# A change to a kernel

A Trainium2 kernel in Tile for eight cores. Each change is traced through the code before it is run; then its result is given, and at the end why.

## The inputs

From the reference program:

~~~python
kernel_name = 'mk_pixart_resid_d1_seqx_r4_3f8715'
~~~

The reference program's inputs, by name, type and shape, before any split over the cores:

~~~text
x: bfloat16 [16, 128, 256]
ctx_1024: bfloat16 [16, 128, 256]
condB_tau: bfloat16 [16]
fside_BxS2_0: bfloat16 [16, 128]
L0_xcond_Wq: bfloat16 [256, 256]
L0_xcond_bq: bfloat16 [256]
L0_xcond_Wk: bfloat16 [256, 256]
L0_xcond_bk: bfloat16 [256]
L0_xcond_Wv: bfloat16 [256, 256]
L0_xcond_bv: bfloat16 [256]
L0_xcond_Wo: bfloat16 [256, 256]
L0_xcond_bo: bfloat16 [256]
L0_ffn_W1: bfloat16 [8, 256, 1024]
L0_ffn_b1: bfloat16 [8, 1024]
L0_ffn_W2: bfloat16 [8, 1024, 256]
L0_ffn_b2: bfloat16 [8, 256]
L0_ffn_Wr: bfloat16 [256, 8]
L0_ffn_br: bfloat16 [8]
~~~

## The kernel

This version passes the check below.

~~~python
import concourse.bass as bass
from concourse import mybir
from concourse.masks import make_identity
BF = mybir.dt.bfloat16
F32 = mybir.dt.float32
AF = mybir.ActivationFunctionType
OP = mybir.AluOpType
AX = mybir.AxisListType
def input_shard_spec():
    c = ("core_a", "core_b", "hbm")
    return {
        "x": (c, None, None),
        "ctx_1024": (c, None, None),
        "condB_tau": (c,),
        "fside_BxS2_0": (c, None),
    }
def kernel(tc, ins, outs):
    nc = tc.nc
    out = outs[0]
    x_d, ctx_d = ins["x"], ins["ctx_1024"]
    with (
        tc.sbuf_pool(name="const", bufs=1) as cp,
        tc.sbuf_pool(name="work", bufs=2) as wp,
        tc.tile_pool(name="ps", bufs=8, space=bass.MemoryType.PSUM) as pp,
    ):
        def psum(shape, dt=F32):
            return pp.tile(shape, dt, name="ps", tag="ps")
        ctx = cp.tile([128, 2, 256], BF, name="ctx")
        x = cp.tile([128, 2, 256], BF, name="x")
        nc.sync.dma_start(out=ctx[:], in_=ctx_d[:, :, :].rearrange("b s d -> s b d"))
        nc.scalar.dma_start(out=x[:], in_=x_d[:, :, :].rearrange("b s d -> s b d"))
        W = {}
        for n, eng in (("k", nc.sync), ("q", nc.scalar), ("v", nc.sync), ("o", nc.scalar)):
            W[n] = cp.tile([128, 2, 256], BF, name="W" + n)
            eng.dma_start(out=W[n][:], in_=ins["L0_xcond_W" + n][:, :].rearrange("(t p) i -> p t i", p=128))
        tau = cp.tile([128, 2], BF, name="tau")
        nc.gpsimd.dma_start(out=tau[:], in_=ins["condB_tau"][:].unsqueeze(0).broadcast_to([128, 2]))
        ident = cp.tile([128, 128], BF, name="ident")
        make_identity(nc, ident[:])
        ones1 = cp.tile([1, 128], BF, name="ones1")
        nc.vector.memset(ones1[:], 1.0)
        aq_l = cp.tile([2, 16, 32], BF, name="aq_l")
        ak_l = cp.tile([2, 16, 32], BF, name="ak_l")
        aq_r = cp.tile([2, 2, 128], BF, name="aq_r")
        ak_r = cp.tile([2, 2, 128], BF, name="ak_r")
        for t in (aq_l, ak_l):
            nc.vector.memset(t[:], 0.0)
            nc.vector.memset(t[:, :, 16:17], 1.0)
            nc.vector.memset(t[0:1, :, 16:17], 0.0)
        nc.vector.memset(ak_l[0:1, :, 17:18], -1.0)
        nc.vector.memset(aq_r[:], 4.0)
        nc.vector.memset(ak_r[:], 4.0)
        nc.gpsimd.dma_start(out=aq_l[0:1, :, 0:16], in_=ins["L0_xcond_bq"][:].rearrange("(o h c) -> o h c", o=1, c=16))
        nc.gpsimd.dma_start(out=ak_l[0:1, :, 0:16], in_=ins["L0_xcond_bk"][:].rearrange("(o h c) -> o h c", o=1, c=16))
        nc.gpsimd.dma_start(out=ak_r[1:2], in_=ins["fside_BxS2_0"][:, :].unsqueeze(0))
        nc.vector.tensor_copy(aq_r[0:1], tau[0:1, :].unsqueeze(2).broadcast_to([1, 2, 128]))
        nc.vector.tensor_scalar(aq_r[:], aq_r[:], 0.25, None, OP.mult)
        nc.vector.tensor_scalar(ak_r[:], ak_r[:], 0.25, None, OP.mult)
        bv = cp.tile([1, 256], BF, name="bv")
        bo = cp.tile([1, 256], BF, name="bo")
        nc.gpsimd.dma_start(out=bv[:], in_=ins["L0_xcond_bv"][:].unsqueeze(0))
        nc.gpsimd.dma_start(out=bo[:], in_=ins["L0_xcond_bo"][:].unsqueeze(0))
        b1r = cp.tile([64, 128], BF, name="b1r")
        nc.gpsimd.dma_start(out=b1r[:], in_=ins["L0_ffn_b1"][:, :].rearrange("e (j p) -> (e j) p", p=128))
        b2 = cp.tile([8, 256], BF, name="b2")
        nc.gpsimd.dma_start(out=b2[:], in_=ins["L0_ffn_b2"][:, :])
        wr = cp.tile([128, 2, 8], BF, name="wr")
        nc.gpsimd.dma_start(out=wr[:], in_=ins["L0_ffn_Wr"][:, :].rearrange("(t p) e -> p t e", p=128))
        br = cp.tile([1, 8], BF, name="br")
        nc.gpsimd.dma_start(out=br[:], in_=ins["L0_ffn_br"][:].unsqueeze(0))
        w1, w2 = [], []
        for e in range(8):
            a = cp.tile([128, 2, 1024], BF, name=f"w1_{e}")
            nc.sync.dma_start(out=a[:], in_=ins["L0_ffn_W1"][e].rearrange("(k p) n -> p k n", p=128))
            w1.append(a)
            b = cp.tile([128, 8, 256], BF, name=f"w2_{e}")
            nc.sync.dma_start(out=b[:], in_=ins["L0_ffn_W2"][e].rearrange("(j p) d -> p j d", p=128))
            w2.append(b)
        mhalf = cp.tile([128, 2], F32, name="mhalf")
        nc.vector.memset(mhalf[:], -0.5)
        def stats(src, b, mv):
            st = wp.tile([128, 6], F32, name="st")
            nc.vector.bn_stats(st[:], src)
            nc.vector.bn_aggr(mv[:, b, :], st[:])
        def rstd_of(mv, rs):
            nc.vector.tensor_scalar(rs[:], mv[:, :, 1], 1e-5, None, OP.add)
            nc.gpsimd.tensor_tensor(rs[:], rs[:], mhalf[:], OP.pow)
        mv1 = cp.tile([128, 2, 2], F32, name="mv1")
        rs1 = cp.tile([128, 2], F32, name="rs1")
        for b in range(2):
            stats(x[:, b, :], b, mv1)
        rstd_of(mv1, rs1)
        rt1 = cp.tile([128, 2], F32, name="rt1")
        nc.vector.scalar_tensor_tensor(rt1[:], rs1[:], 0.25, tau[:], OP.mult, OP.mult)
        xs = cp.tile([128, 2, 256], BF, name="xs")
        for b in range(2):
            nc.vector.tensor_scalar(xs[:, b, :], x[:, b, :], mv1[:, b, 0:1], rt1[:, b : b + 1], OP.subtract, OP.mult)
        def transp(src, dst_fn, eng):
            ps = psum([128, 2, 256], BF)
            for kt in range(2):
                for t in range(2):
                    nc.tensor.transpose(ps[:, kt, t * 128 : (t + 1) * 128], src[:, t, kt * 128 : (kt + 1) * 128], ident[:])
            dst_fn(ps)
        wkT = cp.tile([128, 2, 16, 32], BF, name="wkT")
        wqT = cp.tile([128, 2, 16, 32], BF, name="wqT")
        nc.gpsimd.memset(wkT[:], 0.0)
        nc.gpsimd.memset(wqT[:], 0.0)
        wvT = cp.tile([128, 2, 256], BF, name="wvT")
        woT = cp.tile([128, 2, 256], BF, name="woT")
        ctxT = cp.tile([128, 2, 256], BF, name="ctxT")
        xsT = cp.tile([128, 2, 256], BF, name="xsT")
        def padcopy(dst, eng):
            def f(ps):
                for kt in range(2):
                    eng(out=dst[:, kt, :, 0:16], in_=ps[:, kt, :].rearrange("p (h c) -> p h c", c=16))
            return f
        vcopy = nc.vector.tensor_copy
        acopy = nc.scalar.copy
        transp(ctx, lambda ps: acopy(out=ctxT[:], in_=ps[:]), None)
        transp(W["k"], padcopy(wkT, acopy), None)
        transp(W["q"], padcopy(wqT, acopy), None)
        transp(xs, lambda ps: vcopy(out=xsT[:], in_=ps[:]), None)
        transp(W["v"], lambda ps: acopy(out=wvT[:], in_=ps[:]), None)
        transp(W["o"], lambda ps: acopy(out=woT[:], in_=ps[:]), None)
        qt = cp.tile([128, 4, 256], BF, name="qt")
        kt_ = cp.tile([128, 4, 256], BF, name="kt")
        for dst, wT, src, al, ar, cpy in ((kt_, wkT, ctxT, ak_l, ak_r, vcopy), (qt, wqT, xsT, aq_l, aq_r, acopy)):
            for o2 in range(2):
                ps = psum([128, 2, 256])
                for o in range(2):
                    ot = o2 * 2 + o
                    sl = slice(ot * 4, ot * 4 + 4)
                    nc.tensor.matmul(ps[:, o, :], lhsT=al[:, sl, :], rhs=ar[:], start=True, stop=False)
                    for k in range(2):
                        nc.tensor.matmul(ps[:, o, :], lhsT=wT[:, k, sl, :], rhs=src[:, k, :], start=False, stop=(k == 1))
                cpy(out=dst[:, o2 * 2 : o2 * 2 + 2, :], in_=ps[:])
        va = cp.tile([128, 2, 16, 17], BF, name="va")
        nc.gpsimd.memset(va[:, :, :, 16:17], 1.0)
        for b in range(2):
            ps = psum([128, 16, 16])
            nc.tensor.matmul(ps[:], lhsT=ones1[:], rhs=bv[:], start=True, stop=False)
            for k in range(2):
                nc.tensor.matmul(ps[:], lhsT=ctxT[:, k, b * 128 : b * 128 + 128], rhs=wvT[:, k, :], start=False, stop=(k == 1))
            vcopy(out=va[:, b, :, 0:16], in_=ps[:])
        x2 = cp.tile([128, 2, 256], F32, name="x2")
        msp = cp.tile([128, 2, 4, 4, 32], BF, name="msp")
        nc.gpsimd.memset(msp[:], 0.0)
        for b in range(2):
            tb = slice(b * 128, b * 128 + 128)
            pa = psum([128, 4, 128])
            nc.tensor.matmul(pa[:], lhsT=ident[:], rhs=qt[:, :, tb], start=True, stop=False, skip_group_check=True)
            for j in range(4):
                ps = psum([128, 4, 128])
                r = slice(32 * j, 32 * j + 32)
                for ot in range(4):
                    nc.tensor.matmul(ps[:, ot, :], lhsT=qt[r, ot, tb], rhs=kt_[r, ot, tb], start=True, stop=True)
                with nc.allow_low_precision(reason="row max in bf16"):
                    nc.vector.tensor_reduce(out=msp[:, b, :, j, 17], in_=ps[:], axis=AX.X, op=OP.max)
            for ot in range(4):
                nc.tensor.matmul(pa[:, ot, :], lhsT=msp[:, b, ot], rhs=ident[:], start=False, stop=True, skip_group_check=True)
            qa = wp.tile([128, 4, 128], BF, name="qa")
            acopy(out=qa[:], in_=pa[:])
            po = psum([128, 16, 17])
            for j in range(4):
                ps = psum([128, 4, 128])
                r = slice(32 * j, 32 * j + 32)
                for ot in range(4):
                    nc.tensor.matmul(ps[:, ot, :], lhsT=kt_[r, ot, tb], rhs=qa[r, ot, :], start=True, stop=True)
                pt = wp.tile([128, 4, 128], BF, name="pt", bufs=4)
                nc.scalar.activation(pt[:], ps[:], AF.Exp)
                for ot in range(4):
                    h = ot * 4 + j
                    nc.tensor.matmul(po[:, h, :], lhsT=pt[:, ot, :], rhs=va[:, b, h, :], start=True, stop=True)
            rec = wp.tile([128, 16], F32, name="rec")
            nc.vector.reciprocal(rec[:], po[:, :, 16])
            at = wp.tile([128, 16, 16], BF, name="at")
            nc.vector.tensor_tensor(at[:], po[:, :, 0:16], rec[:].unsqueeze(2).broadcast_to([128, 16, 16]), OP.mult)
            pt_ = psum([128, 2, 128], BF)
            for k in range(2):
                nc.tensor.transpose(pt_[:, k, :], at[:].rearrange("p h c -> p (h c)")[:, k * 128 : k * 128 + 128], ident[:])
            atT = wp.tile([128, 2, 128], BF, name="atT")
            vcopy(out=atT[:], in_=pt_[:])
            pr = psum([128, 256])
            nc.tensor.matmul(pr[:], lhsT=ones1[:], rhs=bo[:], start=True, stop=False)
            for k in range(2):
                nc.tensor.matmul(pr[:], lhsT=atT[:, k, :], rhs=woT[:, k, :], start=False, stop=(k == 1))
            nc.vector.tensor_tensor(x2[:, b, :], pr[:], x[:, b, :], OP.add)
        mv2 = cp.tile([128, 2, 2], F32, name="mv2")
        rs2 = cp.tile([128, 2], F32, name="rs2")
        for b in range(2):
            stats(x2[:, b, :], b, mv2)
        rstd_of(mv2, rs2)
        xl = cp.tile([128, 2, 256], BF, name="xl")
        for b in range(2):
            nc.vector.tensor_scalar(xl[:, b, :], x2[:, b, :], mv2[:, b, 0:1], rs2[:, b : b + 1], OP.subtract, OP.mult)
        xlT = cp.tile([128, 2, 256], BF, name="xlT")
        transp(xl, lambda ps: vcopy(out=xlT[:], in_=ps[:]), None)
        wgt = cp.tile([128, 2, 8], F32, name="wgt")
        wT = cp.tile([8, 256], BF, name="wT")
        wb = cp.tile([128, 2, 8], BF, name="wb")
        for b in range(2):
            pl = psum([128, 8])
            nc.tensor.matmul(pl[:], lhsT=ones1[:], rhs=br[:], start=True, stop=False)
            for k in range(2):
                nc.tensor.matmul(pl[:], lhsT=xlT[:, k, b * 128 : b * 128 + 128], rhs=wr[:, k, :], start=False, stop=(k == 1))
            mx = wp.tile([128, 8], F32, name="mx")
            nc.vector.max(mx[:], pl[:])
            nm = wp.tile([128, 1], F32, name="nm")
            nc.vector.tensor_scalar(nm[:], mx[:, 0:1], -1.0, None, OP.mult)
            ex = wp.tile([128, 8], F32, name="ex")
            nc.scalar.activation(ex[:], pl[:], AF.Exp, bias=nm[:])
            em = wp.tile([128, 8], F32, name="em")
            nc.vector.scalar_tensor_tensor(em[:], pl[:], mx[:, 1:2], ex[:], OP.is_ge, OP.mult)
            sm = wp.tile([128, 1], F32, name="sm")
            nc.vector.reduce_sum(sm[:], em[:], axis=AX.X)
            nc.vector.reciprocal(sm[:], sm[:])
            nc.vector.tensor_scalar(wgt[:, b, :], em[:], sm[:], None, OP.mult)
            vcopy(out=wb[:, b, :], in_=wgt[:, b, :])
        pw = psum([8, 256], BF)
        for b in range(2):
            nc.tensor.transpose(pw[:, b * 128 : b * 128 + 128], wb[:, b, :], ident[:])
        vcopy(out=wT[:], in_=pw[:])
        pb = psum([128, 64], BF)
        nc.tensor.transpose(pb[:], b1r[:], ident[0:64, 0:64])
        b1T = cp.tile([128, 64], F32, name="b1T")
        vcopy(out=b1T[:], in_=pb[:])
        acc = cp.tile([128, 2, 256], F32, name="acc")
        for b in range(2):
            pc = psum([128, 256])
            nc.tensor.matmul(pc[:], lhsT=wT[:, b * 128 : b * 128 + 128], rhs=b2[:], start=True, stop=True)
            nc.vector.tensor_tensor(acc[:, b, :], pc[:], x2[:, b, :], OP.add)
        ob = cp.tile([128, 2, 256], BF, name="ob")
        for e in range(8):
            h = wp.tile([128, 8, 256], BF, name="h")
            for j2 in range(4):
                ps = psum([128, 2, 256])
                for jj in range(2):
                    j = j2 * 2 + jj
                    for k in range(2):
                        nc.tensor.matmul(ps[:, jj, :], lhsT=w1[e][:, k, j * 128 : j * 128 + 128], rhs=xlT[:, k, :], start=(k == 0), stop=(k == 1))
                    nc.scalar.activation(h[:, j, :], ps[:, jj, :], AF.Gelu_apprx_tanh, bias=b1T[:, e * 8 + j : e * 8 + j + 1])
            for b in range(2):
                py = psum([128, 256])
                for j in range(8):
                    nc.tensor.matmul(py[:], lhsT=h[:, j, b * 128 : b * 128 + 128], rhs=w2[e][:, j, :], start=(j == 0), stop=(j == 7))
                dst = ob if e == 7 else acc
                nc.vector.scalar_tensor_tensor(dst[:, b, :], py[:], wgt[:, b, e : e + 1], acc[:, b, :], OP.mult, OP.add)
        every = cp.tile([128, 8, 512], BF, name="every")
        with tc.collective(replica_groups=[list(range(8))], shared_outs=[every[:]], sems=1) as cc:
            (recv,) = cc.sems
            inc = cc.remote_dma_broadcast_einops(every[:], ob[:].rearrange("p b d -> p (b d)"), remote_sem=recv, repeat="R p f -> S p R f")
            cc.wait_inc(recv, 16, acquire=[every[:]])
        nc.sync.dma_start(
            out=out[:, :, :].rearrange("(r b) s d -> s r b d", b=2),
            in_=every[:].rearrange("p r (b d) -> p r b d", b=2),
        )
~~~

## The check

Each version is built for the chip and then run in the instruction-level simulator with its race detector on. The run must end, and the outputs must be finite and agree with the reference within bounds. A version can fail by a data race, a semaphore race, a deadlock, NaN or inf, wrong values, a read of memory that it has not written, or a refusal by the build. The simulator fills memory that was never written with NaN and refuses most reads of bytes that still belong to an earlier tile. Tile gives a tile its slot at its first write; tiles of one tag take their slots in the order in which the code first writes them, while other ready work may be reordered; a deadlock over slots is found when the kernel is built.

## Change 1, to the kernel above

~~~diff
--- before.py
+++ after.py
@@ -3,6 +3,8 @@
 from concourse.masks import make_identity
 BF = mybir.dt.bfloat16
 F32 = mybir.dt.float32
+I32 = mybir.dt.int32
+F16 = mybir.dt.float16
 AF = mybir.ActivationFunctionType
 OP = mybir.AluOpType
 AX = mybir.AxisListType
@@ -60,14 +62,25 @@
         bo = cp.tile([1, 256], BF, name="bo")
         nc.gpsimd.dma_start(out=bv[:], in_=ins["L0_xcond_bv"][:].unsqueeze(0))
         nc.gpsimd.dma_start(out=bo[:], in_=ins["L0_xcond_bo"][:].unsqueeze(0))
-        b1r = cp.tile([64, 128], BF, name="b1r")
-        nc.gpsimd.dma_start(out=b1r[:], in_=ins["L0_ffn_b1"][:, :].rearrange("e (j p) -> (e j) p", p=128))
+        b1r = cp.tile([128, 128], BF, name="b1r")
+        nc.vector.memset(b1r[64:128], 0.0)
+        nc.gpsimd.dma_start(out=b1r[0:64], in_=ins["L0_ffn_b1"][:, :].rearrange("e (j p) -> (e j) p", p=128))
         b2 = cp.tile([8, 256], BF, name="b2")
         nc.gpsimd.dma_start(out=b2[:], in_=ins["L0_ffn_b2"][:, :])
         wr = cp.tile([128, 2, 8], BF, name="wr")
         nc.gpsimd.dma_start(out=wr[:], in_=ins["L0_ffn_Wr"][:, :].rearrange("(t p) e -> p t e", p=128))
-        br = cp.tile([1, 8], BF, name="br")
-        nc.gpsimd.dma_start(out=br[:], in_=ins["L0_ffn_br"][:].unsqueeze(0))
+        brb = cp.tile([128, 8], BF, name="brb")
+        nc.gpsimd.dma_start(out=brb[:], in_=ins["L0_ffn_br"][:].unsqueeze(0).broadcast_to([128, 8]))
+        ones = cp.tile([128, 128], BF, name="ones")
+        nc.vector.memset(ones[:], 1.0)
+        tri = cp.tile([128, 128], BF, name="tri")
+        nc.gpsimd.affine_select(out=tri[:], in_=ones[:], pattern=[[1, 128]], compare_op=OP.is_ge, fill=0.0, base=0, channel_multiplier=-1)
+        iota8 = cp.tile([128, 8], F32, name="iota8")
+        nc.gpsimd.iota(iota8[:], pattern=[[1, 8]], base=0, channel_multiplier=0, allow_small_or_imprecise_dtypes=True)
+        iota256 = cp.tile([128, 256], BF, name="iota256")
+        nc.gpsimd.iota(iota256[:], pattern=[[1, 256]], base=1, channel_multiplier=0, allow_small_or_imprecise_dtypes=True)
+        iota512 = cp.tile([128, 512], F16, name="iota512")
+        nc.gpsimd.iota(iota512[:], pattern=[[1, 512]], base=1, channel_multiplier=0, allow_small_or_imprecise_dtypes=True)
         w1, w2 = [], []
         for e in range(8):
             a = cp.tile([128, 2, 1024], BF, name=f"w1_{e}")
@@ -142,7 +155,20 @@
             for k in range(2):
                 nc.tensor.matmul(ps[:], lhsT=ctxT[:, k, b * 128 : b * 128 + 128], rhs=wvT[:, k, :], start=False, stop=(k == 1))
             vcopy(out=va[:, b, :, 0:16], in_=ps[:])
+        wrc = cp.tile([128, 2, 8], F32, name="wrc")
+        o256 = cp.tile([128, 128], BF, name="o256")
+        nc.vector.memset(o256[:], 1.0 / 256.0)
+        pm = psum([128, 8])
+        for k in range(2):
+            nc.tensor.matmul(pm[:], lhsT=o256[:], rhs=wr[:, k, :], start=(k == 0), stop=(k == 1))
+        nc.vector.tensor_tensor(wrc[:], wr[:], pm[:].unsqueeze(1).broadcast_to([128, 2, 8]), OP.subtract)
+        b2T = cp.tile([128, 2, 8], F32, name="b2T")
+        pb = psum([128, 2, 8], BF)
+        for k in range(2):
+            nc.tensor.transpose(pb[:, k, :], b2[:, k * 128 : k * 128 + 128], ident[0:8, 0:8])
+        vcopy(out=b2T[:], in_=pb[:])
         x2 = cp.tile([128, 2, 256], F32, name="x2")
+        x2T = cp.tile([128, 2, 2, 128], F32, name="x2T")
         msp = cp.tile([128, 2, 4, 4, 32], BF, name="msp")
         nc.gpsimd.memset(msp[:], 0.0)
         for b in range(2):
@@ -185,6 +211,14 @@
             for k in range(2):
                 nc.tensor.matmul(pr[:], lhsT=atT[:, k, :], rhs=woT[:, k, :], start=False, stop=(k == 1))
             nc.vector.tensor_tensor(x2[:, b, :], pr[:], x[:, b, :], OP.add)
+            px2 = psum([128, 2, 128])
+            for d in range(2):
+                ds_ = slice(d * 128, d * 128 + 128)
+                nc.tensor.matmul(px2[:, d, :], lhsT=bo[:, ds_], rhs=ones1[:], start=True, stop=False)
+                nc.tensor.matmul(px2[:, d, :], lhsT=x[:, b, ds_], rhs=ident[:], start=False, stop=False)
+                for k in range(2):
+                    nc.tensor.matmul(px2[:, d, :], lhsT=woT[:, k, ds_], rhs=atT[:, k, :], start=False, stop=(k == 1))
+            acopy(out=x2T[:, b], in_=px2[:])
         mv2 = cp.tile([128, 2, 2], F32, name="mv2")
         rs2 = cp.tile([128, 2], F32, name="rs2")
         for b in range(2):
@@ -193,58 +227,137 @@
         xl = cp.tile([128, 2, 256], BF, name="xl")
         for b in range(2):
             nc.vector.tensor_scalar(xl[:, b, :], x2[:, b, :], mv2[:, b, 0:1], rs2[:, b : b + 1], OP.subtract, OP.mult)
-        xlT = cp.tile([128, 2, 256], BF, name="xlT")
-        transp(xl, lambda ps: vcopy(out=xlT[:], in_=ps[:]), None)
-        wgt = cp.tile([128, 2, 8], F32, name="wgt")
-        wT = cp.tile([8, 256], BF, name="wT")
-        wb = cp.tile([128, 2, 8], BF, name="wb")
+        lg = cp.tile([128, 2, 8], F32, name="lg")
+        mx = cp.tile([128, 2, 8], F32, name="mx")
+        ix = cp.tile([128, 2, 8], mybir.dt.uint32, name="ix")
         for b in range(2):
             pl = psum([128, 8])
-            nc.tensor.matmul(pl[:], lhsT=ones1[:], rhs=br[:], start=True, stop=False)
-            for k in range(2):
-                nc.tensor.matmul(pl[:], lhsT=xlT[:, k, b * 128 : b * 128 + 128], rhs=wr[:, k, :], start=False, stop=(k == 1))
-            mx = wp.tile([128, 8], F32, name="mx")
-            nc.vector.max(mx[:], pl[:])
-            nm = wp.tile([128, 1], F32, name="nm")
-            nc.vector.tensor_scalar(nm[:], mx[:, 0:1], -1.0, None, OP.mult)
-            ex = wp.tile([128, 8], F32, name="ex")
-            nc.scalar.activation(ex[:], pl[:], AF.Exp, bias=nm[:])
-            em = wp.tile([128, 8], F32, name="em")
-            nc.vector.scalar_tensor_tensor(em[:], pl[:], mx[:, 1:2], ex[:], OP.is_ge, OP.mult)
-            sm = wp.tile([128, 1], F32, name="sm")
-            nc.vector.reduce_sum(sm[:], em[:], axis=AX.X)
-            nc.vector.reciprocal(sm[:], sm[:])
-            nc.vector.tensor_scalar(wgt[:, b, :], em[:], sm[:], None, OP.mult)
-            vcopy(out=wb[:, b, :], in_=wgt[:, b, :])
-        pw = psum([8, 256], BF)
-        for b in range(2):
-            nc.tensor.transpose(pw[:, b * 128 : b * 128 + 128], wb[:, b, :], ident[:])
-        vcopy(out=wT[:], in_=pw[:])
-        pb = psum([128, 64], BF)
-        nc.tensor.transpose(pb[:], b1r[:], ident[0:64, 0:64])
-        b1T = cp.tile([128, 64], F32, name="b1T")
-        vcopy(out=b1T[:], in_=pb[:])
-        acc = cp.tile([128, 2, 256], F32, name="acc")
-        for b in range(2):
-            pc = psum([128, 256])
-            nc.tensor.matmul(pc[:], lhsT=wT[:, b * 128 : b * 128 + 128], rhs=b2[:], start=True, stop=True)
-            nc.vector.tensor_tensor(acc[:, b, :], pc[:], x2[:, b, :], OP.add)
-        ob = cp.tile([128, 2, 256], BF, name="ob")
+            for k in range(2):
+                nc.tensor.matmul(pl[:], lhsT=x2T[:, b, k, :], rhs=wrc[:, k, :], start=(k == 0), stop=(k == 1))
+            nc.vector.scalar_tensor_tensor(lg[:, b, :], pl[:], rs2[:, b : b + 1], brb[:], OP.mult, OP.add)
+            nc.vector.max(mx[:, b, :], lg[:, b, :])
+            nc.vector.max_index(ix[:, b, :], mx[:, b, :], lg[:, b, :])
+        ixf = cp.tile([128, 2, 2], F32, name="ixf")
+        vcopy(out=ixf[:], in_=ix[:, :, 0:2])
+        hot = cp.tile([128, 2, 2, 2, 8], BF, name="hot")
+        io_b = iota8[:].unsqueeze(1).unsqueeze(1).broadcast_to([128, 2, 2, 8])
+        ix_b = ixf[:].unsqueeze(3).broadcast_to([128, 2, 2, 8])
+        nc.vector.tensor_tensor(hot[:, :, :, 0, :], io_b, ix_b, OP.is_equal)
+        nc.vector.tensor_tensor(hot[:, :, :, 1, :], io_b, ix_b, OP.is_gt)
+        hs = cp.tile([128, 2, 2, 8], BF, name="hs")
+        nc.vector.tensor_tensor(hs[:], hot[:, :, 0], hot[:, :, 1], OP.add)
+        pc = psum([128, 4, 16])
+        hs2 = hs[:].rearrange("p b g e -> p b (g e)")
+        nc.tensor.matmul(pc[:, 2, :], lhsT=ones[:], rhs=hs2[:, 0], start=True, stop=False)
+        nc.tensor.matmul(pc[:, 2, :], lhsT=ones[:], rhs=hs2[:, 1], start=False, stop=True)
+        nc.tensor.matmul(pc[:, 0, :], lhsT=tri[:], rhs=hs2[:, 0], start=True, stop=True)
+        nc.tensor.matmul(pc[:, 1, :], lhsT=tri[:], rhs=hs2[:, 1], start=True, stop=False)
+        nc.tensor.matmul(pc[:, 1, :], lhsT=ones[:], rhs=hs2[:, 0], start=False, stop=True)
+        ci = cp.tile([1, 16], I32, name="ci")
+        nc.vector.tensor_scalar(ci[:, 0:8], pc[0:1, 2, 0:8], 1.0, None, OP.max)
+        vcopy(out=ci[:, 8:16], in_=pc[0:1, 2, 8:16])
+        ET = mybir.EngineType
+        _, cnt = nc.values_load_multi_w_load_instructions(
+            ci[0:1, 0:8], engines=[ET.PE, ET.Activation, ET.DVE], min_val=1, max_val=256,
+            skip_runtime_bounds_check_because="counts of 256 tokens")
+        _, off = nc.values_load_multi_w_load_instructions(
+            ci[0:1, 8:16], engines=[ET.DVE], min_val=0, max_val=512,
+            skip_runtime_bounds_check_because="prefix sums of counts of 256 tokens, two experts each")
+        posm = cp.tile([128, 2, 8], F32, name="posm")
+        nc.vector.tensor_tensor(posm[:], pc[:, 0:2, 0:8], hs[:, :, 0, :], OP.mult)
+        pg_ = cp.tile([128, 8, 2, 256], BF, name="pgm")
         for e in range(8):
+            for b in range(2):
+                nc.vector.tensor_scalar(pg_[:, e, b, :], iota256[:], posm[:, b, e : e + 1], None, OP.is_equal)
+        offs = cp.tile([128, 8], F32, name="offs")
+        vcopy(out=offs[:], in_=pc[:, 2, 8:16])
+        cpos = cp.tile([128, 2, 8], F32, name="cpos")
+        nc.vector.tensor_tensor(cpos[:], pc[:, 0:2, 0:8], offs[:].unsqueeze(1).broadcast_to([128, 2, 8]), OP.add)
+        sp4 = cp.tile([128, 2, 2, 8], F32, name="sp4")
+        nc.vector.tensor_tensor(sp4[:], hot[:, :, :, 0, :], cpos[:].unsqueeze(2).broadcast_to([128, 2, 2, 8]), OP.mult)
+        sp = cp.tile([128, 2, 2], F32, name="sp")
+        nc.vector.tensor_reduce(out=sp[:], in_=sp4[:], axis=AX.X, op=OP.add)
+        wts = cp.tile([128, 2, 2], F32, name="wts")
+        dd = cp.tile([128, 2], F32, name="dd")
+        nc.vector.tensor_tensor(dd[:], mx[:, :, 1], mx[:, :, 0], OP.subtract)
+        ex = cp.tile([128, 2], F32, name="ex")
+        nc.scalar.activation(ex[:], dd[:], AF.Exp)
+        nc.vector.tensor_scalar(dd[:], ex[:], 1.0, None, OP.add)
+        nc.vector.reciprocal(wts[:, :, 0], dd[:])
+        nc.vector.tensor_tensor(wts[:, :, 1], ex[:], wts[:, :, 0], OP.mult)
+        pw = cp.tile([128, 2, 512], BF, name="pw")
+        for b in range(2):
+            pa_ = wp.tile([128, 512], BF, name="pwa")
+            pb_ = wp.tile([128, 512], BF, name="pwb")
+            nc.vector.tensor_scalar(pa_[:], iota512[:], sp[:, b, 0:1], wts[:, b, 0:1], OP.is_equal, OP.mult)
+            nc.vector.tensor_scalar(pb_[:], iota512[:], sp[:, b, 1:2], wts[:, b, 1:2], OP.is_equal, OP.mult)
+            nc.vector.tensor_tensor(pw[:, b, :], pa_[:], pb_[:], OP.add)
+        def shapes(eng, full):
+            r1 = [eng.shape_register(3 * e) for e in range(8)]
+            rb = [eng.shape_register(3 * e + 1) for e in range(8)]
+            r2 = [eng.shape_register(3 * e + 2) for e in range(8)]
+            for e in range(8):
+                if full:
+                    eng.move_shape(
+                        [r1[e], rb[e], r2[e]],
+                        [[(1, cnt[e])], [(0, cnt[e]), (1, 2)], [(1, cnt[e]), (256, 2)]])
+                else:
+                    eng.move_shape([r2[e]], [[(1, cnt[e]), (256, 2)]])
+            return r1, rb, r2
+        t1, tb_, t2 = shapes(nc.tensor, True)
+        _, _, a2 = shapes(nc.scalar, False)
+        _, _, v2 = shapes(nc.vector, False)
+        ys = cp.tile([128, 2, 768], BF, name="ys")
+        for e in range(8):
+            def n1(ap):
+                return ap.shape_from_register(t1[e])
+            px = psum([128, 2, 256])
+            for k in range(2):
+                for b in range(2):
+                    nc.tensor.matmul(n1(px[:, k, :]), lhsT=xl[:, b, k * 128 : k * 128 + 128], rhs=n1(pg_[:, e, b, :]), start=(b == 0), stop=(b == 1))
+            xg = wp.tile([128, 2, 256], BF, name="xg")
+            nc.vector.tensor_copy(out=xg[:].shape_from_register(v2[e]), in_=px[:].shape_from_register(v2[e]))
             h = wp.tile([128, 8, 256], BF, name="h")
             for j2 in range(4):
                 ps = psum([128, 2, 256])
+                c = e * 8 + j2 * 2
+                nc.tensor.matmul(
+                    ps[:].shape_from_register(t2[e]), lhsT=b1r[:],
+                    rhs=ident[:, c : c + 2].unsqueeze(2).broadcast_to([128, 2, 256]).shape_from_register(tb_[e]),
+                    start=True, stop=False, skip_group_check=True)
                 for jj in range(2):
                     j = j2 * 2 + jj
                     for k in range(2):
-                        nc.tensor.matmul(ps[:, jj, :], lhsT=w1[e][:, k, j * 128 : j * 128 + 128], rhs=xlT[:, k, :], start=(k == 0), stop=(k == 1))
-                    nc.scalar.activation(h[:, j, :], ps[:, jj, :], AF.Gelu_apprx_tanh, bias=b1T[:, e * 8 + j : e * 8 + j + 1])
-            for b in range(2):
-                py = psum([128, 256])
+                        nc.tensor.matmul(n1(ps[:, jj, :]), lhsT=w1[e][:, k, j * 128 : j * 128 + 128], rhs=n1(xg[:, k, :]), start=False, stop=(k == 1), skip_group_check=True)
+                nc.scalar.activation(h[:, j2 * 2 : j2 * 2 + 2, :].shape_from_register(a2[e]), ps[:].shape_from_register(a2[e]), AF.Gelu_apprx_tanh)
+            py = psum([128, 2, 256])
+            for dt in range(2):
                 for j in range(8):
-                    nc.tensor.matmul(py[:], lhsT=h[:, j, b * 128 : b * 128 + 128], rhs=w2[e][:, j, :], start=(j == 0), stop=(j == 7))
-                dst = ob if e == 7 else acc
-                nc.vector.scalar_tensor_tensor(dst[:, b, :], py[:], wgt[:, b, e : e + 1], acc[:, b, :], OP.mult, OP.add)
+                    nc.tensor.matmul(n1(py[:, dt, :]), lhsT=w2[e][:, j, dt * 128 : dt * 128 + 128], rhs=n1(h[:, j, :]), start=(j == 0), stop=(j == 7))
+            for dt in range(2):
+                nc.vector.tensor_scalar(ys[:, dt, bass.ds(off[e], 256)], py[:, dt, :], b2T[:, dt, e : e + 1], None, OP.add)
+        sw = cp.tile([128, 4, 2, 128], BF, name="sw")
+        for c2 in range(2):
+            pt2 = psum([128, 2, 2, 128], BF)
+            for c in range(2):
+                for b in range(2):
+                    cc_ = c2 * 2 + c
+                    nc.tensor.transpose(pt2[:, c, b, :], pw[:, b, cc_ * 128 : cc_ * 128 + 128], ident[:])
+            vcopy(out=sw[:, c2 * 2 : c2 * 2 + 2], in_=pt2[:])
+        yr = cp.tile([128, 4, 256], BF, name="yr")
+        for c2 in range(2):
+            pt2 = psum([128, 2, 2, 128], BF)
+            for c in range(2):
+                for dt in range(2):
+                    cc_ = c2 * 2 + c
+                    nc.tensor.transpose(pt2[:, c, dt, :], ys[:, dt, cc_ * 128 : cc_ * 128 + 128], ident[:])
+            (vcopy if c2 else acopy)(out=yr[:, c2 * 2 : c2 * 2 + 2], in_=pt2[:].rearrange("p c t f -> p c (t f)"))
+        ob = cp.tile([128, 2, 256], BF, name="ob")
+        for b in range(2):
+            po = psum([128, 256])
+            for c in range(4):
+                nc.tensor.matmul(po[:], lhsT=sw[:, c, b, :], rhs=yr[:, c, :], start=(c == 0), stop=(c == 3))
+            nc.vector.tensor_tensor(ob[:, b, :], po[:], x2[:, b, :], OP.add)
         every = cp.tile([128, 8, 512], BF, name="every")
         with tc.collective(replica_groups=[list(range(8))], shared_outs=[every[:]], sems=1) as cc:
             (recv,) = cc.sems
~~~

### Trace

1. The hunks, in order.
- Adds `I32` and `F16`.
- `b1r` grows to 128 rows: 64..127 memset, 0..63 loaded. `br` is replaced by `brb` [128,8]. New constants: `ones`, `tri`, `iota8`, `iota256`, `iota512`.
- Before attention: `wrc`, `o256`, PSUM tiles `pm` and `pb` (tag "ps"), `b2T`, `x2T`.
- Inside the attention loop: PSUM tile `px2`, copied to `x2T[:, b]`.
- The router is rewritten: `lg`, `mx`, `ix`, `hot`, `hs`, PSUM tile `pc`, `ci`, registers `cnt` and `off`, one-hots `pg_`, weights `pw`.
- Shape registers 3e, 3e+1 and 3e+2 on three engines; `ys` [128,2,768].
- The expert loop works on `cnt[e]` columns instead of 256: tiles `px`, `xg`, `h`, `ps`, `py`.
- Recombination: `sw`, `yr`, `po`, `ob`. The collective is unchanged.

2. Constants. Does anything read `b1r` rows 64..127 unwritten? `nc.vector.memset(b1r[64:128], 0.0)` covers them, and the DMA covers the rest. `tri` keeps `ones` where i - p >= 0, so `lhsT=tri` gives an inclusive prefix over tokens p <= i. `iota256` holds 1..256, exact in bf16; `iota512` holds 1..512, exact in fp16. The iotas and the select are GpSimd writes to SBUF, so no PSUM operand is involved. These close.

3. `wrc` and `b2T`. `pm` sums `wr`/256 over both halves of d, giving the column mean on every partition; 1/256 is exact in bf16. `wrc` is `wr` minus that mean, so x2·wrc equals (x2 - mean)·wr. The `tensor_tensor` has one PSUM input, `pm`, which is allowed. `pb[:, k, :]` is [128,8] from `b2[:, k*128...]` with `ident[0:8, 0:8]`; both k are written before `vcopy`. No unwritten byte here.

4. `px2`. For d=0: bias with start=True, x transposed through `ident`, then two `woT`/`atT` products. The d=1 start clears the bank's bits, but d=0 is complete by then and its data stays, as the Trainium skill's PSUM page says that only bits are cleared. All 256 columns are written before `acopy`. `x2T[:, b]` is filled for b=0 and 1, then read in `pl`.

5. Routing. `hot[...,0,:]` is e == ix and `hot[...,1,:]` is e > ix. The column sums of `hs` are therefore the count of expert e and the number of assignments to lower experts. `pc[:, 2]`, `pc[:, 0]` and `pc[:, 1]` are written one group after another; plane 3 is never written. Is it read? The readers are `pc[0:1, 2, ...]`, `pc[:, 0:2, 0:8]` and `pc[:, 2, 8:16]`, so it is not. `posm` is zero for unassigned tokens and `iota256` starts at 1, so they match no column. Counts total 512; `off` runs from 0 to at most 512.

6. Does `bass.ds(off[e], 256)` leave `ys`? The maximum is 512 + 256 = 768, the exact width. In bounds. A zero count is raised to 1 by `OP.max`; its one spurious column lies at `off[e]`, which is also the next nonempty expert's start and is rewritten, or at column 512 if nothing follows.

7. Expert loop, input side, taking e=0 with an example cnt = 64. `n1(px[:, k, :])` writes columns 0..63 of each half. The read to `xg` uses `v2[e]`, shape (1,64),(256,2): the same 64 columns. The matmuls read `n1(xg[:, k, :])`, columns 0..63. This closes.

8. Hidden side. The bias matmul writes `t2[e]`, 2×64 columns, from `ident[:, c : c+2]` with step 0 for 64 and step 1 for 2; c+1 at the last trip is 56+6+1 = 63, a loaded row. It has start=True, so its own columns get their bits set and the `w1` products accumulate. The Gelu reads `a2[e]`, the same columns, and writes `h` there. `n1(h[:, j, :])` reads 64 columns. This closes as well.

9. Output side. The writer is `nc.tensor.matmul(n1(py[:, dt, :]), ...)`, columns 0..63 of each half of `py`. The reader is `nc.vector.tensor_scalar(ys[:, dt, bass.ds(off[e], 256)], py[:, dt, :], ...)`, with no shape register: columns 0..255. Who wrote columns 64..255 of this tile? No other line writes `py`; there is no memset and no full-width matmul, and b2 is added in the reading instruction, not through the array. The start flag clears bits and leaves unwritten data, so those bytes hold what an earlier user of the bank left.

10. Can the widths be equal? Only if cnt[e] is 256, meaning every token chose that expert. Eight counts sum to 512, so at most two experts can have 256 and at least six read past what they wrote. Middle trip e=4 and last trip e=7 behave alike. With eight banks cycling through tag "ps", the tail belongs to an earlier tile such as a `px` or `ps` of this loop.

11. Does the value matter? Expert e's garbage lands in `ys` from off+cnt onward. Expert e+1 starts exactly there and overwrites 256 columns; the last expert's garbage lies at 512 and above, while `yr` reads only 0..511. The final numbers would survive finite garbage. The overlapping writes are all VectorE in the same tensor, ordered by the tracker. The arithmetic tolerates the tail, but the read itself still happens, and the check refuses it.

12. Recombination. `pw` matches slot numbers `off` + position against 1..512, so slot s is column s-1 of `ys`, consistent. `sw` and `yr` are fully written before `po`; each bf16 PSUM tile is 1 KiB. No further fault.

13. Weighing: space growth is small beside the free SBUF, and operands are legal as far as printed. The full-width read of `py` after a `cnt[e]`-wide write is certain for at least six experts on any schedule, and comes before any output exists. The forecast is a refused read of bytes that the tile never received; the residual doubt is whether the bookkeeping treats a register-shaped write as covering the whole tile.

Verdict before the run: it reads memory that it has not written, or goes out of bounds (chance of passing: 22 in 100).

### Result

The version read memory that it had not written, or went out of bounds.

~~~text
concourse.bass_interp.WorkerFailure: Worker process crashed during simulation: 1 (exit code 1), 2 (exit code 1), 3 (exit code 1), 4 (exit code 1), 5 (exit code 1), 6 (exit code 1), 7 (exit code 1), 8 (exit code 1)
Worker 1 raised RuntimeError: Attempt to read data for psum tensor ps_856 (id: 49) accessed memory that's potentially conflicting with
- ps_457 (line 29, id: 34)
(The other workers' errors are in this exception's `raised`, and on stderr.)
~~~

## Trying a fix

Step 9 found it. Counting the kernel's `psum(...)` calls from one makes the 49th, the message's `ps_856` (id 49), the `py` of expert 0; id 34 (`ps_457`) is then likely a score tile of batch 1. Its bytes remain in the columns of `py` past `cnt[0]`.

~~~diff
--- before.py
+++ after.py
@@ -332,4 +332,5 @@
                 nc.scalar.activation(h[:, j2 * 2 : j2 * 2 + 2, :].shape_from_register(a2[e]), ps[:].shape_from_register(a2[e]), AF.Gelu_apprx_tanh)
             py = psum([128, 2, 256])
+            nc.vector.memset(py[:], 0.0)
             for dt in range(2):
                 for j in range(8):
~~~

The memset writes all 512 fp32 columns of `py`, so its full-width read finds only bytes of its own tile; the first matmul of each half has start=True and overwrites the zeros. Tails become finite and are overwritten or lie at 512 and above. No space is added. The remaining risk is a fault that this early stop hid, in the register offset into `ys`, the recombination or the routing of near ties; it weighs less than the clear cure. Chance of passing: 82 in 100.

The patched version passed the check.

The run confirms that the uncovered columns of `py` were the fault, and that no second one was hidden; it does not confirm the reading of id 34, and the patched version was not run on a chip. The patch cures the read: every column now belongs to `py`. The matmuls into `py` now also wait for a full-width VectorE write. The narrow matmuls stay. Register-shaping the `py` read and the matching `ys` write would be another place for a fix; it was not run.

## Why change 1 failed

The check's own words give the rule: the simulator refuses most reads of bytes that still belong to an earlier tile. Before the change every matmul into `py` covered its full width, so its full-width reader was safe.

By the code a chip would likely give the right result even unpatched (not run): each tail in `ys` is overwritten by the next expert or lies at 512 and above, while `yr` reads columns 0..511.

The trace in hindsight. The forecast of the trace was right; steps 9 and 10 decided it. Step 10's "such as a `px` or `ps` of this loop" was a guess that likely does not fit the first trip: only five "ps" tiles of this loop (`px` and four `ps`) precede `py` there, and if the ids follow the count of `psum(...)` calls, the earlier owner is in the attention loop. Step 13's doubt, that a register-shaped write might count as covering the whole tile, is settled: it does not. Step 11's argument that finite tails do no harm is borne out by the patched version, which still writes them into `ys` and passes.

To carry over. When a change makes matmul output widths depend on a register, compare the shape of every read of that PSUM tile with the shape written, even if later writes would overwrite the excess results.
